# A change to a kernel

A Trainium2 kernel in raw Bass. Each change is traced through the code before it is run; then its result is given, and at the end why.

## The inputs

From the reference program:

~~~python
kernel_name = 'mk_conv_seq_d4_conv_nchw256_r4_f172ab'
~~~

The reference program's inputs, by name, type and shape:

~~~text
x: float32 [8, 64, 16, 16]
L0_conv_Wq: float32 [8, 64]
L0_conv_bq: float32 [8]
L0_conv_Wk: float32 [8, 64]
L0_conv_bk: float32 [8]
L0_conv_Wv: float32 [32, 64]
L0_conv_bv: float32 [32]
L0_conv_Wo: float32 [64, 32]
L0_conv_bo: float32 [64]
L0_conv_gamma: float32 [1]
L1_conv_Wq: float32 [8, 64]
L1_conv_bq: float32 [8]
L1_conv_Wk: float32 [8, 64]
L1_conv_bk: float32 [8]
L1_conv_Wv: float32 [64, 64]
L1_conv_bv: float32 [64]
L2_conv_gamma0: float32 [64]
L2_conv_beta0: float32 [64]
L2_conv_w0: float32 [64, 64, 3, 3]
L2_conv_gamma1: float32 [64]
L2_conv_beta1: float32 [64]
L2_conv_w1: float32 [64, 64, 3, 3]
L3_conv_weight: float32 [4, 4, 16]
L3_conv_bias: float32 [4, 16]
~~~

## The kernel

This version passes the check below. Parts that the changes do not touch are left out, as marked.

~~~python
from contextlib import ExitStack
import concourse.bass as bass
import numpy as np
from concourse import mybir
F32 = mybir.dt.float32
F16 = mybir.dt.float16
BF16 = mybir.dt.bfloat16
U32 = mybir.dt.uint32
ALU = mybir.AluOpType
ACT = mybir.ActivationFunctionType
AX = mybir.AxisListType
P = 128
B, C, H, W = 8, 64, 16, 16
G = 2
PAIRS = B // G
N = H * W
CH = N // P
FREE = PAIRS * N
LAYERS = 2
ITERS = LAYERS * PAIRS
CQ = C // 8
CV = C // 2
PARTS = ((0, 0), (0, 1), (1, 0), (1, 1), (0, 2), (2, 0), (1, 2), (2, 1))
SPLIT = 3
DEPTH = 4
TAPS = 9
WP = W + 2
IMG = (H + 2) * WP
HALF = 512
Q = 4
CJ = C // Q
NTOT = B * N
BN_EPS = 1e-5
WARM = (4, 15, 2, 14, 3, 15)
WARM_START = (8, 4, 4, 4)
WARM_ATTENTION = (3, 2, 1)
FP16_ROOM = 128.0
(P_BQ0, P_BK0, P_BQ1, P_BK1, P_GAMMA, P_BO, P_BV0, P_BV1, P_BNG0, P_BNB0, P_BNG1, P_BNB1,
 P_BIAS3, P_MQ1, P_MQ2, P_MK1, P_MK2) = range(17)
P_W3 = 17
P_COLS = P_W3 + Q * Q
K_ID = 0
K_MH = K_ID + P
K_FIRST = K_MH + 1
K_AVG = K_FIRST
K_DIF = K_AVG + P
K_REP = K_DIF + P
K_ONES = K_REP + Q * P
K_MASKJ = K_ONES + P
K_MASKF = K_MASKJ + C
K_HOT = K_MASKF + P
K_EPSN = K_HOT + Q
K_COLS = K_EPSN + C + 1
SHIFTS = SPLIT * G * CH
A_Q0, A_K0, A_V0, A_O0, A_Q1, A_K1, A_V1 = (P * n for n in range(7))
A_COLS = 7 * P
def constants():
    part = np.arange(P)
# ... lines 59 to 61 left out
    k[:, K_ID:K_ID + P] = np.eye(P)
    k[:, K_AVG:K_AVG + P] = 0.5 * same_c
    k[:, K_DIF:K_DIF + P] = np.where(same_c, np.where(same_g, 0.5, -0.5), 0)
    for q in range(Q):
        k[:C, K_REP + q * P:K_REP + (q + 1) * P] = (
            (part[:C, None] // CJ == q) & (part[:C, None] % CJ == part[None, :] % CJ))
    k[:, K_ONES:K_ONES + P] = 1.0 / (P * C * TAPS)
    k[:, K_MASKJ:K_MASKJ + C] = part[:, None] % CJ == part[None, :C] % CJ
    k[:, K_MASKF:K_MASKF + P] = same_g & (part[:, None] % CJ == part[None, :] % CJ)
    k[:, K_HOT:K_HOT + Q] = (part[:, None] % C) // CJ == np.arange(Q)
# ... lines 72 to 74 left out
def selectors():
    rows = np.arange(SHIFTS)[:, None, None] % (G * CH)
    return np.broadcast_to(rows == np.arange(G * CH)[None, :, None], (SHIFTS, G * CH, P)).astype(np.float32)
def build(nc, x, attn_w, params, consts, select, conv_w, out):
    with ExitStack() as ctx:
        def sb(name, shape, dt=F32):
            return ctx.enter_context(nc.sbuf_tensor(name, shape, dt))
        def sem(name):
            return ctx.enter_context(nc.semaphore(name))
        xs = [sb(f"x{n}", [P, FREE]) for n in range(LAYERS + 1)]
        aw = sb("aw", [P, A_COLS])
        prm = sb("prm", [P, P_COLS])
        kst = sb("kst", [P, K_COLS])
        sel = sb("sel", [SHIFTS, G * CH, P])
        cw = [sb(f"cw{n}", [P, TAPS, C]) for n in range(2)]
# ... lines 90 to 107 left out
        ident16 = sb("ident16", [P, P], BF16)
        stats = [sb(f"stats{n}", [P, 6 * k]) for n, k in ((0, PAIRS), (1, PAIRS), (2, 1))]
        mv = [sb(f"mv{n}", [P, 2]) for n in range(3)]
        comb = [sb(f"comb{n}", [P, 3]) for n in range(2)]
        pre = sb("pre", [P, 1])
        var = [sb(f"var{n}", [P, 1]) for n in range(2)]
        rstd = [sb(f"rstd{n}", [P, 1]) for n in range(2)]
        bn_s = [sb(f"bn_s{n}", [P, 1]) for n in range(2)]
        bn_b = [sb(f"bn_b{n}", [P, 1]) for n in range(2)]
        bn_t = [sb(f"bn_t{n}", [P, 8]) for n in range(2)]
        sign = [sb(f"sign{n}", [P, TAPS, C]) for n in range(2)]
        taps = [sb(f"taps{n}", [P, TAPS, C], BF16) for n in range(2)]
        wabs = [sb(f"wabs{n}", [P, 1]) for n in range(2)]
        emean = sb("emean", [P, 2])
        act32 = sb("act32", [P, FREE])
        conv_in = [[sb(f"conv_in{n}{g}", [P, PAIRS, H + 2, WP], F16) for g in range(G)] for n in range(2)]
        xc = sb("xc", [P, FREE])
        yc = sb("yc", [P, FREE])
        warm = sb("warm", [P, HALF], BF16)
        yt = sb("yt", [P, FREE // P, G, C + 1])
        gmask = sb("gmask", [C, Q, CJ])
        cov = sb("cov", [C, Q + 1])
        dmean = sb("dmean", [P, 1])
        means = sb("means", [P, Q])
        dd = sb("dd", [P, Q, Q])
        own = sb("own", [P, Q])
        bias3 = sb("bias3", [P, 1])
        tt = sb("tt", [P, Q, 2 * Q])
# ... lines 136 to 144 left out
        banks = [ctx.enter_context(nc.psum_tensor(f"bank{n}", [P, HALF], F32)) for n in range(8)]
# ... lines 146 to 148 left out
        pb_conv = [[banks[n] for n in ns] for ns in ((0, 1, 4, 5), (6, 7, 2, 0))]
        pb_small = banks[3]
        pb_e = banks[2]
        pb_yt = banks[4:6]
        pb_gram = banks[1]
        pb_out = pb_conv[1]
        pb_warm = banks[6]
        pb_mean = banks[7]
        R_COL = 8
        D_COL = R_COL + Q * (Q + 1)
        x_in = [sem(f"x_in{n}") for n in range(PAIRS)]
        qk0_in, vo0_in, aw1_in = sem("qk0_in"), sem("vo0_in"), sem("aw1_in")
        prm_in, id_in, sel_in, kst_in = sem("prm_in"), sem("id_in"), sem("sel_in"), sem("kst_in")
        cw_in = [sem(f"cw_in{n}") for n in range(2)]
        pads_set = sem("pads_set")
# ... lines 164 to 175 left out
        dve_step, w3_set = sem("dve_step"), sem("w3_set")
        sign_out, taps_out = sem("sign_out"), sem("taps_out")
        wabs_out, e_mm = sem("wabs_out"), sem("e_mm")
        bn_v = sem("bn_v")
        comb_mm = sem("comb_mm")
        var_out, rstd_out, bn_out = sem("var_out"), sem("rstd_out"), sem("bn_out")
        act_out, hi0_out, hi1_out, lo_out = sem("act_out"), sem("hi0_out"), sem("hi1_out"), sem("lo_out")
        conv_mm = sem("conv_mm")
        yc_out = sem("yc_out")
        yt_mm, yt_out = sem("yt_mm"), sem("yt_out")
        gram_mm, cov_out, rep_mm = sem("gram_mm"), sem("cov_out"), sem("rep_mm")
        piv_in, piv_out = sem("piv_in"), sem("piv_out")
        fw_out, fin_mm, stored = sem("fw_out"), sem("fin_mm"), sem("stored")
        bias_mm, bias_out = sem("bias_mm"), sem("bias_out")
        res_act, res_dve = sem("res_act"), sem("res_dve")
        ones_set, dmean_out, warm_set = sem("ones_set"), sem("dmean_out"), sem("warm_set")
        block = ctx.enter_context(nc.Block())
        def x_of(i):
            lay, b = divmod(i, PAIRS)
            return xs[lay][:, b * N:(b + 1) * N]
        def wait_x(eng, i):
            if i < PAIRS:
                eng.wait_ge(x_in[i], 16)
            else:
                eng.wait_ge(x_out, i - PAIRS + 1)
        def lanes(g):
            return slice(g * C, (g + 1) * C)
        def quarter(q):
            return slice(q * N, (q + 1) * N)
        def padded(t, rows, q):
            return t[rows, q, 1:H + 1, 1:W + 1]
        def img(ap):
            return ap.rearrange("p (r w) -> p r w", r=H)
        @block.sync
        def _(sp):
            sp.dma_start(xs[0][:, quarter(0)], x[:, quarter(0)]).then_inc(x_in[0], 16)
            sp.dma_start(prm[:], params).then_inc(prm_in, 16)
            sp.dma_start(aw[:, A_V0:A_Q1], attn_w[:, A_V0:A_Q1]).then_inc(vo0_in, 16)
            sp.dma_start(xs[0][:, quarter(1)], x[:, quarter(1)]).then_inc(x_in[1], 16)
            sp.dma_start(kst[:, 0:K_FIRST], consts[:, 0:K_FIRST]).then_inc(id_in, 16)
            sp.dma_start(sel[:], select).then_inc(sel_in, 16)
            for b in range(2, PAIRS):
                sp.dma_start(xs[0][:, quarter(b)], x[:, quarter(b)]).then_inc(x_in[b], 16)
            sp.dma_start(aw[:, A_Q1:], attn_w[:, A_Q1:]).then_inc(aw1_in, 16)
            for n in range(2):
                sp.dma_start(cw[n][:], conv_w[n].rearrange("p (t c) -> p t c", t=TAPS)).then_inc(cw_in[n], 16)
            sp.dma_start(kst[:, K_FIRST:], consts[:, K_FIRST:]).then_inc(kst_in, 16)
            for k in range(PAIRS):
                sp.wait_ge((res_act, res_dve)[k % 2], k // 2 + 1)
                sp.dma_start(out[:, quarter(k)], res[:, quarter(k)]).then_inc(stored, 16)
            sp.wait_ge(stored, 16 * PAIRS)
        @block.gpsimd
        def _(pool):
            zeroed = [t[:].rearrange("p b r w -> p (b r w)").bitcast(U32) for t in conv_in[0] + conv_in[1]]
            nc.gpsimd.memset(yt[:, :, :, C:C + 1], 1.0).then_inc(ones_set, 1)
            for i in range(ITERS):
                pool.wait_ge(cut_out, 2 * i + 2)
                if i >= 1:
                    pool.wait_ge(parts_out, i)
                nc.gpsimd.tensor_tensor(rest[:], proj[:, i % 2], cut1[:], ALU.subtract).then_inc(rest_out, 1)
                if i < len(zeroed):
                    nc.gpsimd.memset(zeroed[i], 0).then_inc(pads_set, 1)
            for n in range(2):
                pool.wait_ge(sign_out, n + 1)
                pool.wait_ge(pow2_out, n + 1)
                nc.gpsimd.tensor_scalar(taps[n][:], sign[n][:], bn_t[n][:, 2:3], 1.0,
                                        ALU.mult, ALU.mult).then_inc(taps_out, 1)
            pool.wait_ge(id_in, 16)
            mh = kst[:, K_MH:K_MH + 1]
            for n in range(2):
                pool.wait_ge(var_out, n + 1)
                nc.gpsimd.tensor_tensor(rstd[n][:], var[n][:], mh, ALU.pow).then_inc(rstd_out, 1)
            pool.wait_ge(piv_in, 1)
            nc.gpsimd.tensor_tensor(piv[:], dpiv[:], mh, ALU.pow).then_inc(piv_out, 1)
        @block.scalar
        def _(act):
            act.dma_start(aw[:, A_Q0:A_V0], attn_w[:, A_Q0:A_V0]).then_inc(qk0_in, 16)
            nc.scalar.preload_act_table_set("natural_log_exp_and_others")
            act.wait_ge(prm_in, 16)
            def value_weights():
                act.wait_ge(wv0_mm, 1)
                nc.scalar.activation(wv0[:], pb_e[:, 0:P], ACT.Identity,
                                     scale=prm[:, P_GAMMA:P_GAMMA + 1]).then_inc(wv0_set, 1)
            def project_out(i):
                act.wait_ge(qk_mm, i + 1)
                if i >= 2:
                    act.wait_ge(parts_out, i - 1)
                bq, bk = (P_BQ0, P_BK0) if i < PAIRS else (P_BQ1, P_BK1)
                for o, bias in enumerate((bq, bk)):
                    nc.scalar.activation(proj[:, i % 2, o, :], pb_qk[:, o * N:(o + 1) * N], ACT.Identity,
                                         bias=prm[:, bias:bias + 1]).then_inc(qk_out, 1)
            def totals(i, g):
                if i >= 2:
                    act.wait_ge(shift_out, i - 1)
                act.wait_ge(max_out, 2 * i + g + 1)
                for t in range(CH):
                    n = g * CH + t
                    nc.scalar.activation(junk[:, n, :], pb_s[(2 * i + g) % 3][:, t * N:(t + 1) * N], ACT.Exp,
                                         bias=negmax[:, i % 2, n:n + 1],
                                         accum_out=total[:, i % 2, n:n + 1]).then_inc(total_out, 1)
                if g == 1:
                    act.wait_ge(total_out, 4 * i + 4)
                    nc.scalar.activation(lntot[:, i % 2, :], total[:, i % 2, :], ACT.Ln).then_inc(ln_out, 1)
            def exps(i):
                if i >= 2:
                    act.wait_ge(pv_mm, i - 1)
                for g in range(G):
                    act.wait_ge(t_mm, 2 * i + g + 1)
                    nc.scalar.activation(probs[:, i % 2, g], pb_t[g][:].rearrange("p (t n) -> p t n", t=CH),
                                         ACT.Exp).then_inc(exp_out, 1)
            def values_out(i):
                act.wait_ge(v_mm, i + 1)
                if i >= 2:
                    act.wait_ge(pv_mm, i - 1)
                nc.scalar.activation(vt[:, i % 2], pb_v[:, 0:CH * P].rearrange("p (t c) -> p t c", t=CH),
                                     ACT.Identity).then_inc(v_out, 1)
            def shift_rows(i):
                act.wait_ge(rows_mm, i + 1)
                if i >= 2:
                    act.wait_ge(t_mm, 2 * (i - 1))
                nc.scalar.activation(shift_t[:, i % 2, :], pb_shift[0:SHIFTS],
                                     ACT.Identity).then_inc(rows_out, 1)
            for i in range(-3, ITERS):
                if 0 <= i + 1 < ITERS:
                    totals(i + 1, 0)
                if i >= 0:
                    shift_rows(i)
                if 0 <= i + 1 < ITERS:
                    values_out(i + 1)
                if i + 3 < ITERS:
                    project_out(i + 3)
                if i >= 0:
                    exps(i)
                if 0 <= i + 1 < ITERS:
                    totals(i + 1, 1)
                if i == -3:
                    value_weights()
                if i in (ITERS - 3, ITERS - 2):
                    n = i - (ITERS - 3)
                    act.wait_ge(cw_in[n], 16)
                    nc.scalar.activation(sign[n][:], cw[n][:], ACT.Sign).then_inc(sign_out, 1)
            for n in range(2):
                act.wait_ge(bn_out, n + 1)
                for q in range(PAIRS):
                    src = xs[LAYERS][:, quarter(q)] if n == 0 else pb_conv[0][q][:, 0:N]
                    if n == 1:
                        act.wait_ge(lo_out, 2 * q + 2)
                    nc.scalar.activation(act32[:, quarter(q)], src, ACT.Relu, scale=bn_s[n][:],
                                         bias=bn_b[n][:]).then_inc(act_out, 1)
                    if n == 0 and q == 0:
                        act.wait_ge(pads_set, 4)
                    rows = lanes(1)
                    nc.scalar.activation(padded(conv_in[n][1], rows, q), img(src[rows]), ACT.Relu,
                                         scale=bn_s[n][rows], bias=bn_b[n][rows]).then_inc(hi1_out, 1)
            act.wait_ge(ones_set, 1)
            for q in range(PAIRS):
                act.wait_ge(yt_mm, q + 1)
                nc.scalar.activation(yt[:, 2 * q:2 * q + 2, :, 0:C],
                                     pb_yt[q % 2][:, 0:2 * P].rearrange("p (k g c) -> p k g c", k=2, g=G),
                                     ACT.Identity).then_inc(yt_out, 1)
            act.wait_ge(bias_out, 1)
            for q in range(0, PAIRS, 2):
                act.wait_ge(fin_mm, q + 1)
                nc.scalar.activation(res[:, quarter(q)], pb_out[q][:, 0:N], ACT.Identity,
                                     bias=bias3[:]).then_inc(res_act, 1)
        @block.tensor
        def _(pe):
            mm = nc.tensor.matmul
            ident = kst[:, K_ID:K_ID + P]
            def value_weights():
                pe.wait_ge(vo0_in, 16)
                pe.wait_ge(prm_in, 16)
                mm(pb_e[:, 0:P], aw[0:C, A_V0:A_V0 + P], aw[0:C, A_O0:A_O0 + P], start=True, stop=True)
                mm(pb_e[:, P:P + 1], aw[0:C, A_O0:A_O0 + P], prm[0:C, P_BV0:P_BV0 + 1],
                   start=True, stop=True).then_inc(wv0_mm, 1)
            def keep_warm(count, bank=pb_warm):
                for _ in range(count):
                    mm(bank[:], warm[:, 0:P], warm[:], start=True, stop=True)
            def project(i, parts):
                wait_x(pe, i)
                if i >= 1:
                    pe.wait_ge(qk_out, 2 * i)
                if i in (0, PAIRS):
                    pe.wait_ge(qk0_in if i == 0 else aw1_in, 16)
                for o in parts:
                    w = ((A_Q0, A_K0) if i < PAIRS else (A_Q1, A_K1))[o]
                    last = mm(pb_qk[:, o * N:(o + 1) * N], aw[:, w:w + P], x_of(i), start=True, stop=True)
                if 1 in parts:
                    last.then_inc(qk_mm, 1)
# ... lines 365 to 407 left out
            def shifts_to_rows(i):
                pe.wait_ge(shift_out, i + 1)
                if i == 0:
                    pe.wait_ge(id16_set, 1)
                nc.tensor.transpose(pb_shift[0:SHIFTS],
                                    shift_p[:, i % 2].rearrange("p s n -> p (s n)"),
                                    ident16[:]).then_inc(rows_mm, 1)
            def mix(i):
                pe.wait_ge(v_out, i + 1)
                if i >= 1:
                    pe.wait_ge(x_out, i)
                for g in range(G):
                    pe.wait_ge(exp_out, 2 * i + g + 1)
                    for t in range(CH):
                        last = mm(pb_pv[g * C:(g + 1) * C, 0:N], vt[:, i % 2, t, g * C:(g + 1) * C],
                                  probs[:, i % 2, g, t, :], start=(t == 0), stop=(t == CH - 1))
                last.then_inc(pv_mm, 1)
            pe.wait_ge(warm_set, 1)
            keep_warm(WARM_START[0], pb_pv)
            for i in range(-3, ITERS):
# ... lines 428 to 433 left out
                if i + 3 >= ITERS:
                    pe.wait_ge(qk_out, 2 * ITERS)
                    keep_warm(WARM_ATTENTION[0], pb_qk)
                if i >= 0:
# ... lines 438 to 451 left out
            def combine(n):
                mm(pb_small[:, 0:2], kst[:, K_AVG:K_AVG + P], mv[n][:], start=True, stop=True)
                mm(pb_small[:, 2:3], kst[:, K_DIF:K_DIF + P], mv[n][:, 0:1], start=True,
                   stop=True).then_inc(comb_mm, 1)
            def conv_taps(n, q, some):
                for k in some:
                    dy, dx = divmod(k, 3)
                    for g in range(G):
                        last = mm(img(pb_conv[n][q][lanes(g), 0:N]), taps[n][:, k, :],
                                  conv_in[n][g][:, q, dy:dy + H, dx:dx + W],
                                  start=(k == 0), stop=(k == TAPS - 1))
                if k == TAPS - 1:
                    last.then_inc(conv_mm, 1)
            def conv(n, q):
                pe.wait_ge(lo_out, 2 * (n * PAIRS + q + 1))
                conv_taps(n, q, range(TAPS))
            def transposed(q):
                pe.wait_ge(yc_out, q + 1)
                if q >= 2:
                    pe.wait_ge(yt_out, q - 1)
                for k in range(2):
                    col = (2 * q + k) * P
                    last = nc.tensor.transpose(pb_yt[q % 2][:, k * P:(k + 1) * P], yc[:, col:col + P], ident)
                last.then_inc(yt_mm, 1)
            def gram(q):
                pe.wait_ge(yt_out, q + 1)
                for k in range(2 * q, 2 * q + 2):
                    for g in range(G):
                        last = mm(pb_gram[0:C, 0:C + 1], yt[:, k, g, 0:C], yt[:, k, g, :], start=False,
                                  stop=(q == PAIRS - 1 and k == 2 * q + 1 and g == G - 1))
                if q == PAIRS - 1:
                    last.then_inc(gram_mm, 1)
            keep_warm(WARM[0], pb_qk)
            pe.wait_ge(bn_v, 1)
            pe.wait_ge(x_out, ITERS)
            combine(0)
            pe.wait_ge(wabs_out, 2)
# ... lines 489 to 502 left out
            pe.wait_ge(bn_v, 3)
            mm(pb_small[:, 0:1], kst[:, K_AVG:K_AVG + P], mv[2][:, 0:1], start=True, stop=True).then_inc(comb_mm, 1)
            conv(1, 2)
            mm(pb_gram[0:C, 0:C + 1], kst[0:C, K_ID:K_ID + C], kst[0:C, K_EPSN:K_EPSN + C + 1],
               start=True, stop=False)
            transposed(0)
            pe.wait_ge(lo_out, 4 * PAIRS)
            conv_taps(1, PAIRS - 1, range(0, 4))
            gram(0)
            transposed(1)
            conv_taps(1, PAIRS - 1, range(4, TAPS))
            transposed(2)
            gram(1)
            transposed(3)
            gram(2)
            gram(3)
            keep_warm(WARM[4])
            pe.wait_ge(cov_out, 2)
            for q in range(Q):
                mm(pb_small[:, R_COL + q * (Q + 1):R_COL + (q + 1) * (Q + 1)],
                   kst[0:C, K_REP + q * P:K_REP + (q + 1) * P], cov[:], start=True, stop=True)
            mm(pb_small[:, D_COL:D_COL + 1], kst[0:C, K_AVG:K_AVG + P], cov[:, Q:Q + 1],
               start=True, stop=True).then_inc(rep_mm, 1)
            keep_warm(WARM[5])
            pe.wait_ge(fw_out, 1)
            pe.wait_ge(dmean_out, 1)
            mix_w = final_w[:].rearrange("p g q j -> p (g q j)")
            mm(pb_small[:, D_COL + 1:D_COL + 2], mix_w, dmean[:], start=True, stop=True).then_inc(bias_mm, 1)
            for q in range(PAIRS):
                mm(pb_out[q][:, 0:N], mix_w, yc[:, quarter(q)], start=True, stop=True).then_inc(fin_mm, 1)
        @block.vector
        def _(dve):
            ve = nc.vector
            steps = [0]
            def step(ins):
                ins.then_inc(dve_step, 1)
                steps[0] += 1
                dve.wait_ge(dve_step, steps[0])
            ve.memset(warm[:].bitcast(U32), 0).then_inc(warm_set, 1)
            dve.wait_ge(prm_in, 16)
            def power_of_two(n):
                t, col = bn_t[n], (P_BNG0, P_BNG1)[n]
                step(ve.tensor_reduce(t[:, 0:1], prm[:, col:col + 2], AX.X, ALU.max, apply_absolute_value=True))
                step(ve.tensor_scalar(t[:, 1:2], t[:, 0:1], 1e-30, 1.0 / FP16_ROOM, ALU.max, ALU.mult))
                step(ve.tensor_scalar(t[:, 2:3].bitcast(U32), t[:, 1:2].bitcast(U32), 0x7F800000, None,
                                      ALU.bitwise_and))
                ve.reciprocal(t[:, 3:4], t[:, 2:3]).then_inc(pow2_out, 1)
                dve.wait_ge(pow2_out, n + 1)
                step(ve.tensor_scalar(t[:, 4:6], prm[:, col:col + 2], t[:, 3:4], None, ALU.mult))
            def layer_constants():
                dve.wait_ge(wv0_set, 1)
                ve.tensor_scalar(const0[:], pb_e[:, P:P + 1], prm[:, P_BO:P_BO + 1],
                                 prm[:, P_GAMMA:P_GAMMA + 1], ALU.add, ALU.mult).then_inc(const0_set, 1)
                dve.wait_ge(id_in, 16)
                ve.tensor_copy(ident16[:], kst[:, K_ID:K_ID + P]).then_inc(id16_set, 1)
                dve.wait_ge(sel_in, 16)
                ve.tensor_copy(sel16[:], sel[:]).then_inc(sel_set, 1)
            def weight_sum(n):
                dve.wait_ge(cw_in[n], 16)
                ve.tensor_reduce(wabs[n][:], cw[n][:], AX.XY, ALU.add,
                                 apply_absolute_value=True).then_inc(wabs_out, 1)
            def maxima(i, g):
                if i >= 2:
                    dve.wait_ge(shift_out, i - 1)
                dve.wait_ge(s_mm, 2 * i + g + 1)
                ve.tensor_reduce(negmax[:, i % 2, g * CH:(g + 1) * CH],
                                 pb_s[(2 * i + g) % 3][:].rearrange("p (t n) -> p t n", t=CH),
                                 AX.X, ALU.max, negate=True).then_inc(max_out, 1)
            def cut_first(i):
                dve.wait_ge(qk_out, 2 * i + 2)
                if i >= 1:
                    dve.wait_ge(rest_out, i)
                for o, m in enumerate((P_MQ1, P_MK1)):
                    ve.tensor_scalar(cut1[:, o], proj[:, i % 2, o], prm[:, m:m + 1], None,
                                     ALU.mult).then_inc(cut_out, 1)
            def cut_second(i):
                dve.wait_ge(rest_out, i + 1)
                for o, m in enumerate((P_MQ2, P_MK2)):
                    last = ve.tensor_scalar(cut2[:, o], rest[:, o], prm[:, m:m + 1], None, ALU.mult)
                step(last)
                if i >= DEPTH:
                    dve.wait_ge(t_mm, 2 * (i - DEPTH + 1))
                ve.tensor_tensor(qk[:, i % DEPTH], rest[:], cut2[:], ALU.subtract).then_inc(parts_out, 1)
            def shifts(i):
                dve.wait_ge(ln_out, i + 1)
                if i >= 2:
                    dve.wait_ge(rows_mm, i - 1)
                p = shift_p[:, i % 2]
                ve.tensor_tensor(shift[:], negmax[:, i % 2, :], lntot[:, i % 2, :], ALU.subtract)
                step(ve.tensor_tensor(p[:, 0, :], negmax[:, i % 2, :], lntot[:, i % 2, :], ALU.subtract))
                ve.tensor_tensor(shift_r[:], shift[:], p[:, 0, :], ALU.subtract)
                step(ve.tensor_tensor(p[:, 1, :], shift[:], p[:, 0, :], ALU.subtract))
                ve.tensor_tensor(p[:, 2, :], shift_r[:], p[:, 1, :], ALU.subtract).then_inc(shift_out, 1)
            def add_shortcut(i):
                lay, b = divmod(i, PAIRS)
                dve.wait_ge(pv_mm, i + 1)
                const = const0[:] if lay == 0 else prm[:, P_BV1:P_BV1 + 1]
                cols = slice(b * N, (b + 1) * N)
                ve.scalar_tensor_tensor(xs[lay + 1][:, cols], pb_pv[:, 0:N], const, xs[lay][:, cols],
                                        ALU.add, ALU.add).then_inc(x_out, 1)
            def statistics(i):
                b = i - PAIRS
                dve.wait_ge(x_out, i + 1)
                step(ve.bn_stats(stats[0][:, 6 * b:6 * b + 6], xs[LAYERS][:, b * N:(b + 1) * N]))
            for i in range(-3, ITERS + 1):
                if i >= 1:
                    add_shortcut(i - 1)
                if 0 <= i < ITERS:
                    shifts(i)
                if 0 <= i + 2 < ITERS:
                    cut_second(i + 2)
                if 0 <= i + 1 < ITERS:
                    maxima(i + 1, 1)
# ... lines 616 to 620 left out
                    statistics(i - 1)
                if i == -3:
                    layer_constants()
                if i in (ITERS - 2, ITERS - 1):
                    weight_sum(i - (ITERS - 2))
                    power_of_two(i - (ITERS - 2))
            ve.tensor_copy(tt[:, :, Q:2 * Q],
                           prm[:, P_W3:P_W3 + Q * Q].rearrange("p (i r) -> p i r", i=Q)).then_inc(w3_set, 1)
            dve.wait_ge(kst_in, 16)
            for n in range(2):
                if n == 1:
                    dve.wait_ge(e_mm, 1)
                    step(ve.tensor_copy(emean[:], pb_mean[:, 0:2]))
                    step(ve.tensor_scalar(bn_t[1][:, 4:5], bn_t[1][:, 4:5], emean[:, 0:1], None, ALU.mult))
                    step(ve.tensor_tensor(bn_t[1][:, 6:7], emean[:, 0:1], emean[:, 0:1], ALU.mult))
                    for q in range(PAIRS):
                        dve.wait_ge(conv_mm, q + 1)
                        step(ve.bn_stats(stats[1][:, 6 * q:6 * q + 6], pb_conv[0][q][:, 0:N]))
                ve.bn_aggr(mv[n][:], stats[n][:]).then_inc(bn_v, 1)
                dve.wait_ge(comb_mm, n + 1)
                t = bn_t[n]
                step(ve.tensor_copy(comb[n][:], pb_small[:, 0:3]))
                c = comb[n]
                step(ve.scalar_tensor_tensor(var[n][:], c[:, 2:3], c[:, 2:3], c[:, 1:2], ALU.mult, ALU.add))
                factor = 1.0 if n == 0 else t[:, 6:7]
                ve.tensor_scalar(var[n][:], var[n][:], factor, BN_EPS, ALU.mult, ALU.add).then_inc(var_out, 1)
                dve.wait_ge(rstd_out, n + 1)
                step(ve.tensor_tensor(bn_s[n][:], t[:, 4:5], rstd[n][:], ALU.mult))
                ve.scalar_tensor_tensor(bn_b[n][:], c[:, 0:1], bn_s[n][:], t[:, 5:6], ALU.mult, ALU.subtract,
                                        reverse1=True).then_inc(bn_out, 1)
                dve.wait_ge(pads_set, 4)
                for q in range(PAIRS):
                    at = n * PAIRS + q
                    dve.wait_ge(act_out, at + 1)
                    ve.tensor_copy(padded(conv_in[n][0], lanes(0), q),
                                   img(act32[lanes(0), quarter(q)])).then_inc(hi0_out, 1)
                    for g, hi_out in enumerate((hi0_out, hi1_out)):
                        dve.wait_ge(hi_out, at + 1)
                        ve.tensor_tensor(padded(conv_in[n][g], lanes(1 - g), q),
                                         img(act32[lanes(g), quarter(q)]), padded(conv_in[n][g], lanes(g), q),
                                         ALU.subtract).then_inc(lo_out, 1)
            first = quarter(0)
            dve.wait_ge(conv_mm, PAIRS + 1)
            step(ve.scalar_tensor_tensor(yc[:, first], pb_conv[1][0][:, 0:N], emean[:, 1:2],
                                         xs[LAYERS][:, first], ALU.mult, ALU.add))
            step(ve.bn_stats(stats[2][:], yc[:, first]))
            ve.bn_aggr(mv[2][:], stats[2][:]).then_inc(bn_v, 1)
            dve.wait_ge(comb_mm, 3)
            step(ve.tensor_copy(pre[:], pb_small[:, 0:1]))
            ve.tensor_scalar(yc[:, first], yc[:, first], pre[:], None, ALU.subtract).then_inc(yc_out, 1)
            step(ve.tensor_scalar(xc[:, N:], xs[LAYERS][:, N:], pre[:], None, ALU.subtract))
            for q in range(1, PAIRS):
                dve.wait_ge(conv_mm, PAIRS + q + 1)
                ve.scalar_tensor_tensor(yc[:, quarter(q)], pb_conv[1][q][:, 0:N], emean[:, 1:2],
                                        xc[:, quarter(q)], ALU.mult, ALU.add).then_inc(yc_out, 1)
            dve.wait_ge(gram_mm, 1)
            ve.tensor_copy(cov[:, Q:Q + 1], pb_gram[0:C, C:C + 1]).then_inc(cov_out, 1)
            step(ve.tensor_tensor(gmask[:].rearrange("p q j -> p (q j)"), pb_gram[0:C, 0:C],
                                  kst[0:C, K_MASKJ:K_MASKJ + C], ALU.mult))
            ve.tensor_reduce(cov[:, 0:Q], gmask[:], AX.X, ALU.add).then_inc(cov_out, 1)
            dve.wait_ge(rep_mm, 1)
            dve.wait_ge(w3_set, 1)
            rep = pb_small[:, R_COL:R_COL + Q * (Q + 1)].rearrange("p (i r) -> p i r", i=Q)
            step(ve.tensor_scalar(means[:], rep[:, :, Q], 1.0 / NTOT, None, ALU.mult))
            step(ve.tensor_tensor(dd[:], means[:].unsqueeze(2).to_broadcast([P, Q, Q]),
                                  means[:].unsqueeze(1).to_broadcast([P, Q, Q]), ALU.mult))
            step(ve.scalar_tensor_tensor(tt[:, :, 0:Q], rep[:, :, 0:Q], 1.0 / NTOT, dd[:], ALU.mult,
                                         ALU.subtract))
            for j in range(Q - 1):
                left, rows = Q - 1 - j, 2 * Q - 1 - j
                step(ve.reciprocal(inv[:, j:j + 1], tt[:, j, j:j + 1]))
# ... lines 692 to 699 left out
            step(ve.tensor_tensor(own[:], diag, hot, ALU.mult))
            ve.tensor_reduce(dpiv[:], own[:], AX.X, ALU.add).then_inc(piv_in, 1)
            step(ve.tensor_tensor(prod[:], tt[:, :, Q:2 * Q].rearrange("p i r -> p r i"),
                                  hot.unsqueeze(1).to_broadcast([P, Q, Q]), ALU.mult))
            step(ve.tensor_reduce(coef[:], prod[:], AX.X, ALU.add))
            ve.tensor_scalar(dmean[:], pb_small[:, D_COL:D_COL + 1], -2.0 / NTOT, None,
                             ALU.mult).then_inc(dmean_out, 1)
            spread = coef[:].unsqueeze(1).unsqueeze(3).to_broadcast([P, G, Q, CJ])
            step(ve.tensor_tensor(placed[:], kst[:, K_MASKF:K_MASKF + P]
                                  .rearrange("p (g q j) -> p g q j", g=G, q=Q), spread, ALU.mult))
            dve.wait_ge(piv_out, 1)
            ve.tensor_scalar(final_w[:], placed[:], piv[:], None, ALU.mult).then_inc(fw_out, 1)
            dve.wait_ge(bias_mm, 1)
            ve.tensor_scalar(bias3[:], pb_small[:, D_COL + 1:D_COL + 2], prm[:, P_BIAS3:P_BIAS3 + 1], None,
                             ALU.add).then_inc(bias_out, 1)
            dve.wait_ge(bias_out, 1)
            for q in range(1, PAIRS, 2):
                dve.wait_ge(fin_mm, q + 1)
                ve.tensor_scalar(res[:, quarter(q)], pb_out[q][:, 0:N], bias3[:], None,
                                 ALU.add).then_inc(res_dve, 1)
def kernel(**inputs):
    import concourse.bacc as bacc
    from concourse.bass_utils import run_bass_kernel_spmd
    a = {name: np.asarray(v) for name, v in inputs.items()}
    def halves(m):
        return np.concatenate([m, m], axis=0)
    def diagonal(m, rows=C):
        out = np.zeros((P, P), m.dtype)
        out[0:m.shape[0], 0:m.shape[1]] = m
        out[rows:rows + m.shape[0], C:C + m.shape[1]] = m
        return out
    x = a["x"].reshape(G, PAIRS, C, N).transpose(0, 2, 1, 3).reshape(P, FREE)
    def groups(m):
        out = np.zeros(m.shape[:-1] + (C,), m.dtype)
        for n in range(len(PARTS)):
            out[..., n * CQ:(n + 1) * CQ] = m
        return out
# ... lines 737 to 766 left out
    t = {name: nc.dram_tensor(name, v.shape, mybir.dt.from_np(v.dtype), kind="ExternalInput").ap()
         for name, v in arrays.items()}
    out = nc.dram_tensor("out", (P, FREE), F32, kind="ExternalOutput").ap()
# ... lines 770 to 775 left out
~~~

## The check

Each version is built for the chip and then run in the instruction-level simulator with its race detector on. The run must end, and the outputs must be finite and agree with the reference within bounds. A version can fail by a data race, a semaphore race, a deadlock, NaN or inf, wrong values, a read of memory that it has not written, or a refusal by the build. The simulator fills memory that was never written with NaN and refuses most reads of bytes that still belong to an earlier tile.

## Change 1, to the kernel above

~~~diff
--- before.py
+++ after.py
@@ -34,6 +34,7 @@
 WARM = (4, 15, 2, 14, 3, 15)
 WARM_START = (8, 4, 4, 4)
 WARM_ATTENTION = (3, 2, 1)
+E_SQUARE_MIN = 1e-37
 FP16_ROOM = 128.0
 (P_BQ0, P_BK0, P_BQ1, P_BK1, P_GAMMA, P_BO, P_BV0, P_BV1, P_BNG0, P_BNB0, P_BNG1, P_BNB1,
  P_BIAS3, P_MQ1, P_MQ2, P_MK1, P_MK2) = range(17)
@@ -45,7 +46,7 @@
 K_AVG = K_FIRST
 K_DIF = K_AVG + P
 K_REP = K_DIF + P
-K_ONES = K_REP + Q * P
+K_ONES = K_REP + P
 K_MASKJ = K_ONES + P
 K_MASKF = K_MASKJ + C
 K_HOT = K_MASKF + P
@@ -62,9 +63,7 @@
     k[:, K_ID:K_ID + P] = np.eye(P)
     k[:, K_AVG:K_AVG + P] = 0.5 * same_c
     k[:, K_DIF:K_DIF + P] = np.where(same_c, np.where(same_g, 0.5, -0.5), 0)
-    for q in range(Q):
-        k[:C, K_REP + q * P:K_REP + (q + 1) * P] = (
-            (part[:C, None] // CJ == q) & (part[:C, None] % CJ == part[None, :] % CJ))
+    k[:C, K_REP:K_REP + P] = (part[:C, None] % CJ == part[None, :] % CJ) / NTOT
     k[:, K_ONES:K_ONES + P] = 1.0 / (P * C * TAPS)
     k[:, K_MASKJ:K_MASKJ + C] = part[:, None] % CJ == part[None, :C] % CJ
     k[:, K_MASKF:K_MASKF + P] = same_g & (part[:, None] % CJ == part[None, :] % CJ)
@@ -108,8 +107,7 @@
         ident16 = sb("ident16", [P, P], BF16)
         stats = [sb(f"stats{n}", [P, 6 * k]) for n, k in ((0, PAIRS), (1, PAIRS), (2, 1))]
         mv = [sb(f"mv{n}", [P, 2]) for n in range(3)]
-        comb = [sb(f"comb{n}", [P, 3]) for n in range(2)]
-        pre = sb("pre", [P, 1])
+        npre = sb("npre", [P, 1])
         var = [sb(f"var{n}", [P, 1]) for n in range(2)]
         rstd = [sb(f"rstd{n}", [P, 1]) for n in range(2)]
         bn_s = [sb(f"bn_s{n}", [P, 1]) for n in range(2)]
@@ -118,7 +116,9 @@
         sign = [sb(f"sign{n}", [P, TAPS, C]) for n in range(2)]
         taps = [sb(f"taps{n}", [P, TAPS, C], BF16) for n in range(2)]
         wabs = [sb(f"wabs{n}", [P, 1]) for n in range(2)]
+        esq, einv, eps1 = (sb(name, [P, 1]) for name in ("esq", "einv", "eps1"))
         emean = sb("emean", [P, 2])
+        z0 = sb("z0", [P, N])
         act32 = sb("act32", [P, FREE])
         conv_in = [[sb(f"conv_in{n}{g}", [P, PAIRS, H + 2, WP], F16) for g in range(G)] for n in range(2)]
         xc = sb("xc", [P, FREE])
@@ -127,6 +127,7 @@
         yt = sb("yt", [P, FREE // P, G, C + 1])
         gmask = sb("gmask", [C, Q, CJ])
         cov = sb("cov", [C, Q + 1])
+        cov_q = sb("cov_q", [C, Q, Q + 1])
         dmean = sb("dmean", [P, 1])
         means = sb("means", [P, Q])
         dd = sb("dd", [P, Q, Q])
@@ -155,7 +156,7 @@
         pb_warm = banks[6]
         pb_mean = banks[7]
         R_COL = 8
-        D_COL = R_COL + Q * (Q + 1)
+        pb_bias = banks[4]
         x_in = [sem(f"x_in{n}") for n in range(PAIRS)]
         qk0_in, vo0_in, aw1_in = sem("qk0_in"), sem("vo0_in"), sem("aw1_in")
         prm_in, id_in, sel_in, kst_in = sem("prm_in"), sem("id_in"), sem("sel_in"), sem("kst_in")
@@ -180,10 +181,11 @@
         comb_mm = sem("comb_mm")
         var_out, rstd_out, bn_out = sem("var_out"), sem("rstd_out"), sem("bn_out")
         act_out, hi0_out, hi1_out, lo_out = sem("act_out"), sem("hi0_out"), sem("hi1_out"), sem("lo_out")
-        conv_mm = sem("conv_mm")
-        yc_out = sem("yc_out")
+        conv_mm, stats_out, z0_out = sem("conv_mm"), sem("stats_out"), sem("z0_out")
+        yc_out, pre_out, xc_out = sem("yc_out"), sem("pre_out"), sem("xc_out")
         yt_mm, yt_out = sem("yt_mm"), sem("yt_out")
         gram_mm, cov_out, rep_mm = sem("gram_mm"), sem("cov_out"), sem("rep_mm")
+        sum_mm = sem("sum_mm")
         piv_in, piv_out = sem("piv_in"), sem("piv_out")
         fw_out, fin_mm, stored = sem("fw_out"), sem("fin_mm"), sem("stored")
         bias_mm, bias_out = sem("bias_mm"), sem("bias_out")
@@ -302,6 +304,10 @@
                     shift_rows(i)
                 if 0 <= i + 1 < ITERS:
                     values_out(i + 1)
+                if i >= ITERS - 2:
+                    n = i - (ITERS - 2)
+                    act.wait_ge(cw_in[n], 16)
+                    nc.scalar.activation(sign[n][:], cw[n][:], ACT.Sign).then_inc(sign_out, 1)
                 if i + 3 < ITERS:
                     project_out(i + 3)
                 if i >= 0:
@@ -310,23 +316,35 @@
                     totals(i + 1, 1)
                 if i == -3:
                     value_weights()
-                if i in (ITERS - 3, ITERS - 2):
-                    n = i - (ITERS - 3)
-                    act.wait_ge(cw_in[n], 16)
-                    nc.scalar.activation(sign[n][:], cw[n][:], ACT.Sign).then_inc(sign_out, 1)
             for n in range(2):
+                if n == 1:
+                    act.wait_ge(stats_out, 1)
+                    nc.scalar.activation(z0[:], pb_conv[0][0][:, 0:N], ACT.Identity).then_inc(z0_out, 1)
                 act.wait_ge(bn_out, n + 1)
                 for q in range(PAIRS):
                     src = xs[LAYERS][:, quarter(q)] if n == 0 else pb_conv[0][q][:, 0:N]
+                    if n == 1 and q == 0:
+                        act.wait_ge(z0_out, 1)
+                        src = z0[:]
                     if n == 1:
                         act.wait_ge(lo_out, 2 * q + 2)
-                    nc.scalar.activation(act32[:, quarter(q)], src, ACT.Relu, scale=bn_s[n][:],
-                                         bias=bn_b[n][:]).then_inc(act_out, 1)
-                    if n == 0 and q == 0:
+                    if q == 0:
                         act.wait_ge(pads_set, 4)
+                        rows = lanes(0)
+                        nc.scalar.activation(padded(conv_in[n][0], rows, q), img(src[rows]), ACT.Relu,
+                                             scale=bn_s[n][rows], bias=bn_b[n][rows]).then_inc(hi0_out, 1)
+                    else:
+                        nc.scalar.activation(act32[:, quarter(q)], src, ACT.Relu, scale=bn_s[n][:],
+                                             bias=bn_b[n][:]).then_inc(act_out, 1)
                     rows = lanes(1)
                     nc.scalar.activation(padded(conv_in[n][1], rows, q), img(src[rows]), ACT.Relu,
                                          scale=bn_s[n][rows], bias=bn_b[n][rows]).then_inc(hi1_out, 1)
+            act.wait_ge(comb_mm, 3)
+            nc.scalar.activation(npre[:], pb_small[:, 0:1], ACT.Identity, scale=-1.0).then_inc(pre_out, 1)
+            act.wait_ge(pre_out, 1)
+            for q in range(1, PAIRS):
+                nc.scalar.activation(xc[:, quarter(q)], xs[LAYERS][:, quarter(q)], ACT.Identity,
+                                     bias=npre[:]).then_inc(xc_out, 1)
             act.wait_ge(ones_set, 1)
             for q in range(PAIRS):
                 act.wait_ge(yt_mm, q + 1)
@@ -505,12 +523,12 @@
             conv(1, 2)
             mm(pb_gram[0:C, 0:C + 1], kst[0:C, K_ID:K_ID + C], kst[0:C, K_EPSN:K_EPSN + C + 1],
                start=True, stop=False)
-            transposed(0)
             pe.wait_ge(lo_out, 4 * PAIRS)
             conv_taps(1, PAIRS - 1, range(0, 4))
+            transposed(0)
+            conv_taps(1, PAIRS - 1, range(4, TAPS))
+            transposed(1)
             gram(0)
-            transposed(1)
-            conv_taps(1, PAIRS - 1, range(4, TAPS))
             transposed(2)
             gram(1)
             transposed(3)
@@ -518,16 +536,14 @@
             gram(3)
             keep_warm(WARM[4])
             pe.wait_ge(cov_out, 2)
-            for q in range(Q):
-                mm(pb_small[:, R_COL + q * (Q + 1):R_COL + (q + 1) * (Q + 1)],
-                   kst[0:C, K_REP + q * P:K_REP + (q + 1) * P], cov[:], start=True, stop=True)
-            mm(pb_small[:, D_COL:D_COL + 1], kst[0:C, K_AVG:K_AVG + P], cov[:, Q:Q + 1],
-               start=True, stop=True).then_inc(rep_mm, 1)
+            mm(pb_small[:, R_COL:R_COL + Q * (Q + 1)], kst[0:C, K_REP:K_REP + P],
+               cov_q[:].rearrange("p i r -> p (i r)"), start=True, stop=True).then_inc(rep_mm, 1)
+            mm(pb_bias[:, 0:1], kst[0:C, K_AVG:K_AVG + P], cov[:, Q:Q + 1], start=True, stop=True).then_inc(sum_mm, 1)
             keep_warm(WARM[5])
             pe.wait_ge(fw_out, 1)
             pe.wait_ge(dmean_out, 1)
             mix_w = final_w[:].rearrange("p g q j -> p (g q j)")
-            mm(pb_small[:, D_COL + 1:D_COL + 2], mix_w, dmean[:], start=True, stop=True).then_inc(bias_mm, 1)
+            mm(pb_bias[:, 1:2], mix_w, dmean[:], start=True, stop=True).then_inc(bias_mm, 1)
             for q in range(PAIRS):
                 mm(pb_out[q][:, 0:N], mix_w, yc[:, quarter(q)], start=True, stop=True).then_inc(fin_mm, 1)
         @block.vector
@@ -605,10 +621,12 @@
                 dve.wait_ge(x_out, i + 1)
                 step(ve.bn_stats(stats[0][:, 6 * b:6 * b + 6], xs[LAYERS][:, b * N:(b + 1) * N]))
             for i in range(-3, ITERS + 1):
-                if i >= 1:
+                if 1 <= i <= PAIRS:
                     add_shortcut(i - 1)
                 if 0 <= i < ITERS:
                     shifts(i)
+                if i > PAIRS:
+                    add_shortcut(i - 1)
                 if 0 <= i + 2 < ITERS:
                     cut_second(i + 2)
                 if 0 <= i + 1 < ITERS:
@@ -621,71 +639,85 @@
                     statistics(i - 1)
                 if i == -3:
                     layer_constants()
+                if i == ITERS - 1:
+                    ve.tensor_copy(tt[:, :, Q:2 * Q],
+                                   prm[:, P_W3:P_W3 + Q * Q].rearrange("p (i r) -> p i r", i=Q)).then_inc(w3_set, 1)
                 if i in (ITERS - 2, ITERS - 1):
                     weight_sum(i - (ITERS - 2))
                     power_of_two(i - (ITERS - 2))
-            ve.tensor_copy(tt[:, :, Q:2 * Q],
-                           prm[:, P_W3:P_W3 + Q * Q].rearrange("p (i r) -> p i r", i=Q)).then_inc(w3_set, 1)
             dve.wait_ge(kst_in, 16)
+            def parts(n, q):
+                if q == 0:
+                    dve.wait_ge(bn_out, n + 1)
+                    src = xs[LAYERS][:, quarter(0)] if n == 0 else z0[:]
+                    if n == 1:
+                        dve.wait_ge(z0_out, 1)
+                    step(ve.tensor_scalar(act32[:, quarter(0)], src, bn_s[n][:], bn_b[n][:], ALU.mult, ALU.add))
+                    step(ve.tensor_scalar(act32[:, quarter(0)], act32[:, quarter(0)], 0.0, None, ALU.max))
+                else:
+                    dve.wait_ge(act_out, n * (PAIRS - 1) + q)
+                    ve.tensor_copy(padded(conv_in[n][0], lanes(0), q),
+                                   img(act32[lanes(0), quarter(q)])).then_inc(hi0_out, 1)
+                for g, hi_out in enumerate((hi0_out, hi1_out)):
+                    dve.wait_ge(hi_out, n * PAIRS + q + 1)
+                    ve.tensor_tensor(padded(conv_in[n][g], lanes(1 - g), q),
+                                     img(act32[lanes(g), quarter(q)]), padded(conv_in[n][g], lanes(g), q),
+                                     ALU.subtract).then_inc(lo_out, 1)
             for n in range(2):
                 if n == 1:
                     dve.wait_ge(e_mm, 1)
                     step(ve.tensor_copy(emean[:], pb_mean[:, 0:2]))
-                    step(ve.tensor_scalar(bn_t[1][:, 4:5], bn_t[1][:, 4:5], emean[:, 0:1], None, ALU.mult))
-                    step(ve.tensor_tensor(bn_t[1][:, 6:7], emean[:, 0:1], emean[:, 0:1], ALU.mult))
+                    step(ve.tensor_tensor(esq[:], emean[:, 0:1], emean[:, 0:1], ALU.mult))
+                    step(ve.tensor_scalar(esq[:], esq[:], E_SQUARE_MIN, None, ALU.max))
+                    step(ve.reciprocal(einv[:], esq[:]))
+                    step(ve.tensor_scalar(eps1[:], einv[:], BN_EPS, None, ALU.mult))
                     for q in range(PAIRS):
                         dve.wait_ge(conv_mm, q + 1)
-                        step(ve.bn_stats(stats[1][:, 6 * q:6 * q + 6], pb_conv[0][q][:, 0:N]))
+                        ve.bn_stats(stats[1][:, 6 * q:6 * q + 6], pb_conv[0][q][:, 0:N]).then_inc(stats_out, 1)
+                        dve.wait_ge(stats_out, q + 1)
                 ve.bn_aggr(mv[n][:], stats[n][:]).then_inc(bn_v, 1)
                 dve.wait_ge(comb_mm, n + 1)
                 t = bn_t[n]
-                step(ve.tensor_copy(comb[n][:], pb_small[:, 0:3]))
-                c = comb[n]
-                step(ve.scalar_tensor_tensor(var[n][:], c[:, 2:3], c[:, 2:3], c[:, 1:2], ALU.mult, ALU.add))
-                factor = 1.0 if n == 0 else t[:, 6:7]
-                ve.tensor_scalar(var[n][:], var[n][:], factor, BN_EPS, ALU.mult, ALU.add).then_inc(var_out, 1)
+                step(ve.tensor_scalar(var[n][:], pb_small[:, 2:3], pb_small[:, 2:3],
+                                      BN_EPS if n == 0 else eps1[:], ALU.mult, ALU.add))
+                ve.tensor_tensor(var[n][:], pb_small[:, 1:2], var[n][:], ALU.add).then_inc(var_out, 1)
                 dve.wait_ge(rstd_out, n + 1)
                 step(ve.tensor_tensor(bn_s[n][:], t[:, 4:5], rstd[n][:], ALU.mult))
-                ve.scalar_tensor_tensor(bn_b[n][:], c[:, 0:1], bn_s[n][:], t[:, 5:6], ALU.mult, ALU.subtract,
+                ve.scalar_tensor_tensor(bn_b[n][:], pb_small[:, 0:1], bn_s[n][:], t[:, 5:6], ALU.mult, ALU.subtract,
                                         reverse1=True).then_inc(bn_out, 1)
                 dve.wait_ge(pads_set, 4)
-                for q in range(PAIRS):
-                    at = n * PAIRS + q
-                    dve.wait_ge(act_out, at + 1)
-                    ve.tensor_copy(padded(conv_in[n][0], lanes(0), q),
-                                   img(act32[lanes(0), quarter(q)])).then_inc(hi0_out, 1)
-                    for g, hi_out in enumerate((hi0_out, hi1_out)):
-                        dve.wait_ge(hi_out, at + 1)
-                        ve.tensor_tensor(padded(conv_in[n][g], lanes(1 - g), q),
-                                         img(act32[lanes(g), quarter(q)]), padded(conv_in[n][g], lanes(g), q),
-                                         ALU.subtract).then_inc(lo_out, 1)
+                for q in range(PAIRS if n == 0 else PAIRS - 1):
+                    parts(n, q)
             first = quarter(0)
             dve.wait_ge(conv_mm, PAIRS + 1)
             step(ve.scalar_tensor_tensor(yc[:, first], pb_conv[1][0][:, 0:N], emean[:, 1:2],
                                          xs[LAYERS][:, first], ALU.mult, ALU.add))
             step(ve.bn_stats(stats[2][:], yc[:, first]))
             ve.bn_aggr(mv[2][:], stats[2][:]).then_inc(bn_v, 1)
-            dve.wait_ge(comb_mm, 3)
-            step(ve.tensor_copy(pre[:], pb_small[:, 0:1]))
-            ve.tensor_scalar(yc[:, first], yc[:, first], pre[:], None, ALU.subtract).then_inc(yc_out, 1)
-            step(ve.tensor_scalar(xc[:, N:], xs[LAYERS][:, N:], pre[:], None, ALU.subtract))
+            parts(1, PAIRS - 1)
+            dve.wait_ge(pre_out, 1)
+            ve.tensor_scalar(yc[:, first], yc[:, first], npre[:], None, ALU.add).then_inc(yc_out, 1)
             for q in range(1, PAIRS):
                 dve.wait_ge(conv_mm, PAIRS + q + 1)
+                dve.wait_ge(xc_out, q)
                 ve.scalar_tensor_tensor(yc[:, quarter(q)], pb_conv[1][q][:, 0:N], emean[:, 1:2],
                                         xc[:, quarter(q)], ALU.mult, ALU.add).then_inc(yc_out, 1)
             dve.wait_ge(gram_mm, 1)
-            ve.tensor_copy(cov[:, Q:Q + 1], pb_gram[0:C, C:C + 1]).then_inc(cov_out, 1)
             step(ve.tensor_tensor(gmask[:].rearrange("p q j -> p (q j)"), pb_gram[0:C, 0:C],
                                   kst[0:C, K_MASKJ:K_MASKJ + C], ALU.mult))
-            ve.tensor_reduce(cov[:, 0:Q], gmask[:], AX.X, ALU.add).then_inc(cov_out, 1)
+            ve.tensor_copy(cov[:, Q:Q + 1], pb_gram[0:C, C:C + 1]).then_inc(cov_out, 1)
+            step(ve.tensor_reduce(cov[:, 0:Q], gmask[:], AX.X, ALU.add))
+            dve.wait_ge(cov_out, 1)
+            ve.tensor_tensor(cov_q[:], cov[:].unsqueeze(1).to_broadcast([C, Q, Q + 1]),
+                             kst[0:C, K_HOT:K_HOT + Q].unsqueeze(2).to_broadcast([C, Q, Q + 1]),
+                             ALU.mult).then_inc(cov_out, 1)
             dve.wait_ge(rep_mm, 1)
             dve.wait_ge(w3_set, 1)
             rep = pb_small[:, R_COL:R_COL + Q * (Q + 1)].rearrange("p (i r) -> p i r", i=Q)
-            step(ve.tensor_scalar(means[:], rep[:, :, Q], 1.0 / NTOT, None, ALU.mult))
+            step(ve.tensor_copy(means[:], rep[:, :, Q]))
             step(ve.tensor_tensor(dd[:], means[:].unsqueeze(2).to_broadcast([P, Q, Q]),
                                   means[:].unsqueeze(1).to_broadcast([P, Q, Q]), ALU.mult))
-            step(ve.scalar_tensor_tensor(tt[:, :, 0:Q], rep[:, :, 0:Q], 1.0 / NTOT, dd[:], ALU.mult,
-                                         ALU.subtract))
+            step(ve.tensor_tensor(tt[:, :, 0:Q], rep[:, :, 0:Q], dd[:], ALU.subtract))
             for j in range(Q - 1):
                 left, rows = Q - 1 - j, 2 * Q - 1 - j
                 step(ve.reciprocal(inv[:, j:j + 1], tt[:, j, j:j + 1]))
@@ -702,7 +734,8 @@
             step(ve.tensor_tensor(prod[:], tt[:, :, Q:2 * Q].rearrange("p i r -> p r i"),
                                   hot.unsqueeze(1).to_broadcast([P, Q, Q]), ALU.mult))
             step(ve.tensor_reduce(coef[:], prod[:], AX.X, ALU.add))
-            ve.tensor_scalar(dmean[:], pb_small[:, D_COL:D_COL + 1], -2.0 / NTOT, None,
+            dve.wait_ge(sum_mm, 1)
+            ve.tensor_scalar(dmean[:], pb_bias[:, 0:1], -2.0 / NTOT, None,
                              ALU.mult).then_inc(dmean_out, 1)
             spread = coef[:].unsqueeze(1).unsqueeze(3).to_broadcast([P, G, Q, CJ])
             step(ve.tensor_tensor(placed[:], kst[:, K_MASKF:K_MASKF + P]
@@ -710,7 +743,7 @@
             dve.wait_ge(piv_out, 1)
             ve.tensor_scalar(final_w[:], placed[:], piv[:], None, ALU.mult).then_inc(fw_out, 1)
             dve.wait_ge(bias_mm, 1)
-            ve.tensor_scalar(bias3[:], pb_small[:, D_COL + 1:D_COL + 2], prm[:, P_BIAS3:P_BIAS3 + 1], None,
+            ve.tensor_scalar(bias3[:], pb_bias[:, 1:2], prm[:, P_BIAS3:P_BIAS3 + 1], None,
                              ALU.add).then_inc(bias_out, 1)
             dve.wait_ge(bias_out, 1)
             for q in range(1, PAIRS, 2):
~~~

### Trace

1. The diff, hunk by hunk.
- Constants: `E_SQUARE_MIN` is new; `K_REP` shrinks from `Q * P` to `P` columns, shifting later offsets.
- Buffers: `comb` and `pre` go; `npre`, `esq`, `einv`, `eps1`, `z0`, `cov_q` come. `pb_bias = banks[4]` replaces `D_COL`.
- Semaphores: `stats_out`, `z0_out`, `pre_out`, `xc_out`, `sum_mm`.
- ACT: Sign moves; quarter 0 writes `conv_in[n][0]` directly; `z0` is copied from bank 0; ACT makes `npre` and `xc`.
- PE: transposes and taps reorder; one rep matmul; bias matmuls go to bank 4.
- DVE: `add_shortcut` moves for i > 4; the W3 copy moves up; `parts(n, q)`; BN algebra rewritten; `cov_q`; tail scaling changes.

2. Rep algebra. `cov_q[c,i,r] = cov[c,r] * hot[c,i]`, and the weight is `(c%CJ == p%CJ) / NTOT`. The result at (p,i,r) keeps only c with c//16 = i and c%16 = p%16, as the old four matmuls did. The factor 1/2048 is applied once, so `tensor_copy(means)` and the plain subtract match the old scaled forms. The output has 20 fp32 columns from column 8 of bank 3. `K_HOT` holds `(part % C) // CJ`, correct for rows 0:C.

3. BN algebra. The old form was rstd = (E²(d²+v)+eps)^-0.5 with gamma multiplied by E. The new form is (d²+v+eps/E²)^-0.5 = E times the old rstd for E > 0, and gamma is no longer multiplied. E is a mean of absolute values, so it is not negative. With E² at 1e-37, `einv` is 1e37 and `eps1` 1e32: finite. Layer 0 takes BN_EPS directly.

4. Operand legality. `tensor_scalar(var, pb_small[:, 2:3], pb_small[:, 2:3], ...)` has one PSUM tensor input and a PSUM pointer scalar. The Trainium skill's PSUM page allows at most one PSUM tensor input on VectorE and says pointer scalars do not count. With `eps1` both pointers are fp32, satisfying the common-dtype rule. `tensor_tensor(var, pb_small[:, 1:2], var)` and the `bn_b` instruction each have one PSUM tensor. `cov_q` uses two SBUF broadcasts starting at partition 0.

5. Bank 3 lifetime. With `comb` gone, DVE reads `pb_small` until `bn_b`. Can PE overwrite it? The third combine waits `bn_v` 3, which DVE issues after `bn_b` of n=1. The call of combine(1) is in omitted lines, but `mv[1]` exists only at `bn_v` 2, after `bn_b` of n=0. ACT reads column 0 after `comb_mm` 3; DVE waits `pre_out` before yc, and the rep matmul needs `cov_out` 2, which follows. No overlapping access appears.

6. Mixed increments of `hi0_out`. ACT gives n=0,q=0 (value 1); DVE gives q=1..3 (2, 3, 4); ACT gives n=1,q=0 (5); DVE gives 6, 7, 8. Could the fifth come early? ACT waits `bn_out` 2, issued after DVE waited `hi0_out` 4. Could DVE's second precede ACT's first? DVE waits `hi0_out` 1 in `parts(0,0)` before its q=1 copy. Each threshold has one set of increments.

7. `act_out` now gets three increments per n. The waits are n*3+q: 1, 2, 3, then 4, 5, 6. ACT's q=3 of n=1 produces 6, matching `parts(1,3)`.

8. `act32` quarter 0 is now written by DVE. For n=1 the old readers are DVE's own `lo` subtractions of n=0,q=0. They complete before `lo_out` 2, which PE's conv(0,0) waits, and DVE waits `conv_mm` 1 before stats. The multiply-add and max are stepped. `bn_s` is stepped and `bn_b` covered by `bn_out`. ACT rounds the affine once and DVE twice, but `lo` takes the DVE value minus the stored hi, so the hi/lo sum stays near fp32 accuracy.

9. `z0`. ACT copies bank 0 after `stats_out` 1, so DVE's read of that bank is finished; DVE moves on to banks 1, 4, 5. The next writer of bank 0 is conv_taps(1,3), behind `lo_out` 16, whose first n=1 part needs `z0_out`. ACT itself waits `z0_out` 1 before reading. The wait on `bn_out` 2 follows the copy and forms no cycle. Warm-up matmuls in the omitted lines could name another bank; the printed default is bank 6.

10. Deferred `parts(1,3)`. DVE waits `conv_mm` 5 after parts(1,0..2), giving `lo_out` 14. conv(1,0) needs only 10. PE's `bn_v` 3 comes from DVE before `parts(1,3)`; conv(1,2) needs 14; then PE waits 16, given by `parts(1,3)` from `act_out` 6 and `hi1_out` 8. ACT issues those before waiting `comb_mm` 3. There is no cycle. The eps matmul writes bank 1 after `lo_out` 14, by which time ACT's q=1 reads of it are complete.

11. PE tail order. transposed(0) needs `yc_out` 1, which needs `pre_out`: available from ACT. Its bank 4 was read by ACT as `pb_conv[0][2]`, closed by `lo_out` 16. transposed(1) needs `yc_out` 2, from `conv_mm` 6 and `xc_out` 1. transposed(2) needs `yt_out` 1; transposed(3) needs `conv_mm` 8, raised by the taps before it. Interleaved transposes clear bits in banks 4 and 5 only, while accumulation continues in banks 0 and 1.

12. `pb_bias`. PE writes bank 4 after `cov_out` 2, hence after `gram_mm`, hence after `yt_out` 4. DVE reads column 0 after `sum_mm`; the second write waits `dmean_out`. Its start flag clears bits, not column data, and nothing accumulates. DVE's concurrent reads of rep are in bank 3.

13. `cov_out` has a copy increment (1) and a `cov_q` increment (2). DVE waits 1 before `cov_q`, with the reduce stepped; PE waits 2. Both `cov` and `cov_q` are complete then.

14. Moved `add_shortcut`. At DVE i=5, shifts(5) waits `ln_out` 6, from ACT iteration 4. That needs project(7), which wants `x_out` 4, given at DVE i=4. At i=6, ACT iteration 5 has no projection left; mix(5) wants `x_out` 5 from DVE i=5. At i=8 shifts is skipped and add_shortcut(7) runs before statistics(7). Scores, scores_t, values and the PE loop body are partly left out; the printed waits form no cycle.

15. Remaining moves. Sign at i=6,7 keeps its `cw_in` wait and both increments; pool waits 1 and 2. The W3 copy writes `tt` columns that nothing touches before `w3_set` is waited. `xc` quarters 1..3 are written by ACT with `npre` behind `pre_out`, and DVE waits `xc_out` q. SBUF grows by `z0` (1024 bytes) and small tiles, against 1536 bytes saved in `kst`.

16. No fault was found. The riskiest new access is the early ACT read of bank 0 into `z0`, closed by `act.wait_ge(stats_out, 1)` on one side and `pe.wait_ge(lo_out, 4 * PAIRS)` on the other. Residual doubt lies in the omitted PE lines and the PSUM pointer scalar. The forecast is a pass.

Verdict before the run: it passes the check (chance of passing: 86 in 100).

### Result

The version passed the check.

## Why change 1 passed

A near version failed with a data race:

~~~text
PsumBankConflict: PSUM bank conflict (core 0): Activation READ(bank0) and the earlier DVE READ(bank0) both use PSUM bank 0, partitions 0-31, and nothing orders them: the earlier instruction is DVE instruction #158 and engine Activation is only synchronized with DVE instructions through #157.
[cut]
~~~

From that version to this one:

~~~diff
--- before.py
+++ after.py
@@ -119,4 +119,5 @@
         esq, einv, eps1 = (sb(name, [P, 1]) for name in ("esq", "einv", "eps1"))
         emean = sb("emean", [P, 2])
+        z0 = sb("z0", [P, N])
         act32 = sb("act32", [P, FREE])
         conv_in = [[sb(f"conv_in{n}{g}", [P, PAIRS, H + 2, WP], F16) for g in range(G)] for n in range(2)]
@@ -181,5 +182,5 @@
         var_out, rstd_out, bn_out = sem("var_out"), sem("rstd_out"), sem("bn_out")
         act_out, hi0_out, hi1_out, lo_out = sem("act_out"), sem("hi0_out"), sem("hi1_out"), sem("lo_out")
-        conv_mm = sem("conv_mm")
+        conv_mm, stats_out, z0_out = sem("conv_mm"), sem("stats_out"), sem("z0_out")
         yc_out, pre_out, xc_out = sem("yc_out"), sem("pre_out"), sem("xc_out")
         yt_mm, yt_out = sem("yt_mm"), sem("yt_out")
@@ -317,7 +318,13 @@
                     value_weights()
             for n in range(2):
+                if n == 1:
+                    act.wait_ge(stats_out, 1)
+                    nc.scalar.activation(z0[:], pb_conv[0][0][:, 0:N], ACT.Identity).then_inc(z0_out, 1)
                 act.wait_ge(bn_out, n + 1)
                 for q in range(PAIRS):
                     src = xs[LAYERS][:, quarter(q)] if n == 0 else pb_conv[0][q][:, 0:N]
+                    if n == 1 and q == 0:
+                        act.wait_ge(z0_out, 1)
+                        src = z0[:]
                     if n == 1:
                         act.wait_ge(lo_out, 2 * q + 2)
@@ -643,5 +650,7 @@
                 if q == 0:
                     dve.wait_ge(bn_out, n + 1)
-                    src = xs[LAYERS][:, quarter(0)] if n == 0 else pb_conv[0][0][:, 0:N]
+                    src = xs[LAYERS][:, quarter(0)] if n == 0 else z0[:]
+                    if n == 1:
+                        dve.wait_ge(z0_out, 1)
                     step(ve.tensor_scalar(act32[:, quarter(0)], src, bn_s[n][:], bn_b[n][:], ALU.mult, ALU.add))
                     step(ve.tensor_scalar(act32[:, quarter(0)], act32[:, quarter(0)], 0.0, None, ALU.max))
@@ -665,5 +674,6 @@
                     for q in range(PAIRS):
                         dve.wait_ge(conv_mm, q + 1)
-                        step(ve.bn_stats(stats[1][:, 6 * q:6 * q + 6], pb_conv[0][q][:, 0:N]))
+                        ve.bn_stats(stats[1][:, 6 * q:6 * q + 6], pb_conv[0][q][:, 0:N]).then_inc(stats_out, 1)
+                        dve.wait_ge(stats_out, q + 1)
                 ve.bn_aggr(mv[n][:], stats[n][:]).then_inc(bn_v, 1)
                 dve.wait_ge(comb_mm, n + 1)
~~~

The easiest place to break was bank 0, `pb_conv[0][0]`, in the second normalisation, which both ACT and DVE need for quarter 0. The skill's PSUM page states the rule: two different engines on one bank and quadrant at once collide, ScalarE read against VectorE read included. The message enforces the same.

In the near version `parts(1, 0)` read `pb_conv[0][0][:, 0:N]` on DVE after `bn_out`, and ACT read the same bank after the same `bn_out`. Nothing ordered the two. The message says ACT was synchronised only through DVE #157. #157 is likely the `bn_b` instruction that raises `bn_out`, and #158 the `tensor_scalar` in `parts`.

Here, within the second normalisation, DVE reads bank 0 only in its first `bn_stats`, which raises `stats_out`. ACT waits `act.wait_ge(stats_out, 1)` and copies the bank to `z0` in SBUF while DVE goes on to banks 1, 4 and 5. After that both engines take quarter 0 from `z0`: `src = z0[:]` on ACT, and `else z0[:]` on DVE behind `dve.wait_ge(z0_out, 1)`. Quarters 1 to 3 are read from PSUM by ACT alone after `bn_out`, and DVE takes them from `act32`. In the printed lines the next writer of bank 0 is the last convolution, behind `pe.wait_ge(lo_out, 4 * PAIRS)`.

The trace in hindsight. The forecast was right. Step 9 decided it: the ACT copy follows `stats_out` 1, and DVE then moves to banks 1, 4 and 5. It left one half unsaid: `parts(1, 0)` reads `z0` and not bank 0. Step 16 named two closing lines, `stats_out` and `lo_out`, and missed that source, which is what the near version lacked. The result settles, for the simulator, the PSUM pointer scalar of step 4 and the omitted PE lines on which steps 5, 8, 9 and 14 partly rested; it does not settle the pointer scalar for the chip.

To carry over. When work on a PSUM bank is split between ACT and DVE, check read against read as well as write against read: two engines released by the same semaphore must not both take that bank and quadrant where nothing orders the two accesses. Check the source operand of each one.
